# A change to a kernel

A Trainium2 kernel in raw Bass for eight cores. Each change is traced through the code before it is run; then its result is given, and at the end why.

## The inputs

From the reference program:

~~~python
kernel_name = 'mk_conv_seq_d2_conv_nhwc256_r4_4aea4e'
~~~

The reference program's inputs, by name, type and shape, before any split over the cores:

~~~text
x: float32 [32, 56, 56, 64]
L0_conv_kernel: float32 [3, 3, 64]
L1_conv_afno_w1: float32 [2, 16, 4, 32]
L1_conv_afno_b1: float32 [2, 16, 32]
L1_conv_afno_w2: float32 [2, 16, 32, 4]
L1_conv_afno_b2: float32 [2, 16, 4]
L1_conv_wq: float32 [64, 64]
L1_conv_bq: float32 [64]
L1_conv_wk: float32 [64, 64]
L1_conv_bk: float32 [64]
L1_conv_wv: float32 [64, 64]
L1_conv_bv: float32 [64]
L1_conv_lnk_g: float32 [8, 8]
L1_conv_lnk_b: float32 [8, 8]
L1_conv_lnv_g: float32 [8, 8]
L1_conv_lnv_b: float32 [8, 8]
L1_conv_wo: float32 [64, 64]
L1_conv_bo: float32 [64]
L1_conv_w_up: float32 [512, 64]
L1_conv_b_up: float32 [512]
L1_conv_w_down: float32 [64, 512]
L1_conv_b_down: float32 [64]
L1_conv_n1_g: float32 [64]
L1_conv_n1_b: float32 [64]
L1_conv_n2_g: float32 [64]
L1_conv_n2_b: float32 [64]
L1_conv_n3_g: float32 [64]
L1_conv_n3_b: float32 [64]
~~~

## The kernel

This version passes the check below. Parts that the changes do not touch are left out, as marked.

~~~python
from contextlib import ExitStack
import numpy as np
import concourse.bass as bass
import concourse.mybir as mybir
F32 = mybir.dt.float32
I32 = mybir.dt.int32
ALU = mybir.AluOpType
ACT = mybir.ActivationFunctionType
AX_X = mybir.AxisListType.X
B, H, W, C = 32, 56, 56, 64
CORES = 8
BC = B // CORES
PAIRS = BC // 2
TOK = H * W
KW = W // 2 + 1
FREQ = KW * H
NB, EXP, HEADS = 16, 8, 8
BS, DH = C // NB, C // HEADS
# ... lines 19 to 21 left out
EPS, LAM = 1e-5, 0.01
P = 128
BANK = 512
T2 = 2 * W
NT = H // 2
CH = 8 * W
NCH = TOK // CH
QUARTERS = [(0, 7), (7, 7), (14, 7), (21, 8)]
ZT_ORDER = (0, 2, 1, 3, 4, 5, 6, 7)
KW_JOBS = [j for k, n in QUARTERS for j in ((k, 4), (k + 4, n - 4))]
assert sum(n for _, n in QUARTERS) == KW
STEPS = [(n, b) for n in range(len(QUARTERS)) for b in range(2)]
# ... lines 34 to 40 stand in the diff
KV_BANKS = (7, 0, 1, 2, 3, 4, 5)
VT_DVE = (1, 3)
LN1_FROM = NCH - 2
XT_BANK = 0
DOWN_BANKS = {False: (7, 6, 7, 6, 7, 0, 1), True: (7, 6, 7, 6, 7, 6, 7)}
UP_FIRST = [1, 2, 3, 4, 5, 6, 1, 2] + [3, 4, 5, 1, 2, 3, 4, 5]
def whole_chunks(final):
    return range(2, NCH if final else LN1_FROM)
def up_banks(final):
    down, banks = DOWN_BANKS[final], list(UP_FIRST)
    for c in whole_chunks(final):
        banks += [down[c - 1]] + [1 + (6 * (c - 2) + i) % 5 for i in range(6)] + [down[c]]
    return banks if final else banks + [4, 1, 2, 3, 4, 1, 2, 3] + [4, 1, 2, 3, 4, 7, 2, 3]
UP_BANKS = {final: up_banks(final) for final in (False, True)}
# ... lines 55 to 58 left out
NEXT_BANKS = (5, 6)
# ... lines 60 to 63 left out
ZW = KW * 2
DW = 2 * ZW
KP = (KW + 1) // 2
HS = 64
TAPS = [(dy, dx) for dy in range(3) for dx in range(3) if (dy, dx) != (1, 1)]
def constants():
    def angle(a, b, n):
        return 2 * np.pi * ((np.outer(a, b)) % n) / n
    k_w, k_h, pos = np.arange(KW), np.arange(H), np.arange(W)
# ... lines 73 to 76 left out
    a = angle(pos, k_h, H)
    dft_h = np.empty((H, 2, 2, H))
# ... lines 79 to 96 left out
    def sum_to_first(n):
        rest, first = np.eye(n), np.zeros((n, n))
# ... lines 99 to 110 left out
def laid_out(w):
# ... lines 112 to 126 left out
    for n in range(NB):
        c, blk = n // 2, n % 2
        rows = slice(n * BS, (n + 1) * BS)
        cols = slice(n * BS - (c // 2) * 16, (n + 1) * BS - (c // 2) * 16)
# ... lines 131 to 174 left out
def build(nc, x, out, groups, places):
    ctx = ExitStack()
    with ctx:
        def sb(name, shape, dt=F32):
            return ctx.enter_context(nc.sbuf_tensor(name, shape, dt))
        stored = ctx.enter_context(nc.semaphore("stored"))
        sems = []
        def sem(name):
            s = ctx.enter_context(nc.semaphore(name))
            sems.append(s)
            return s
        big = sb("big", [P, 2 * 2 * UC * CH])
        used = groups["prep"].shape[1]
        group_sb = {"first": sb("first_w", list(groups["first"].shape)),
                    "second": sb("second_w", list(groups["second"].shape)), "kept": sb("kept_w", list(groups["kept"].shape)),
                    "prep": big[:, 0:used]}
        wt = {n: group_sb[group][0:shape[0], at:at + shape[1]] for n, (group, at, shape) in places.items()}
# ... lines 192 to 194 left out
        l1_w = sb("l1_w", [P, 2 * P])
        up_w = sb("up_w", [P, FF])
        col = {n: wt["w_cols"][:, i:i + 1] for i, n in enumerate(
            ["n1_g", "n1_b", "n2_g", "n2_b", "n3_g", "n3_b", "bq", "bk", "bv", "bo", "lnv_g", "lnv_b", "b_down"])}
        kv_w = sb("kv_w", [P, 2 * P])
        wo_v, wq_g, gc = sb("wo_v", [P, P]), sb("wq_g", [P, P]), sb("gc", [P, P])
        cb0, qb = sb("cb0", [P, 1]), sb("qb", [P, 1])
# ... lines 202 to 208 stand in the diff
        c1 = sb("c1", [P, NT * P])
        flat = sb("flat", [P, H * ZW])
        zw = flat[:, :].rearrange("p (k h r) -> p k h r", h=H, r=2)
        x3 = flat[:, 0:TOK]
        tk = sb("tk", [P, 2 * KP * P])
        tk_tile = tk[:, :].rearrange("p (t c) -> p t c", c=P)
        tk_part = tk[:, :].rearrange("p (k r c) -> p k r c", k=KP, c=P)
        parts = sb("parts", [P, 4 * FREQ])
        f_sb = parts[:, 0:2 * FREQ]
        f_mov = parts[:, 2 * FREQ:4 * FREQ].rearrange("p (b f) -> p b f", f=FREQ)
        ostage = sb("ostage", [P, TOK])
        diag = ostage[:, 0:(len(TAPS) + 1) * 32]
        u_sb = sb("u_sb", [P, U_SLOTS, CH])
        big = big[:, :].rearrange("p (n u t) -> p n u t", n=2, t=CH)
        f_hid = big
# ... lines 224 to 229 left out
        vhat = sb("vhat", [P, 3, 2, P])
        khat = sb("khat", [P, 3, 2, P + 2])
        sx = sb("sx", [P, 2 * KW * HS])
        spec = sx[:, :].rearrange("p (b k h) -> p b k h", b=2, h=HS)
        vw = sx[:, 0:2 * FREQ].rearrange("p (h k r) -> p h k r", h=H, r=2)
        sq = sb("sq", [P, 2, BANK])
        over = sq
        ln_sum, ln_std, ln_rstd = (sb("ln_" + n, [P, NT * 2]) for n in ("sum", "std", "rstd"))
        kv_sum, kv_std = (sb("kv_" + n, [P, 2, BANK // DH]) for n in ("sum", "std"))
        tap_p = sb("tap_p", [P, (NCH - NEXT_DVE) * CH])
        kv_rstd = sb("kv_rstd", [P, 4, BANK // DH])
        eps, gelu_ready = sb("eps", [P, 1]), sb("gelu_ready", [P, 1])
        ln_half, ln_prod = sb("ln_half", [P, NT * 2]), sb("ln_prod", [P, NT * 2])
        kv_masked, kvt = sb("kv_masked", [P, P]), sb("kvt", [P, P])
        t1 = sb("t1", [P, P])
        mix = sb("mix", [P, P])
        ps = ctx.enter_context(nc.psum_tensor("ps", [P, 8, BANK], F32))
        first_in, second_in, mid_in, top_in, low_in, prep_in, kept_in = (sem(n) for n in (
            "first_in", "second_in", "mid_in", "top_in", "low_in", "prep_in", "kept_in"))
        diag_out, conv_mm, conv_act, conv_done, eps_set, cols_out = (sem(n) for n in (
            "diag_out", "conv_mm", "conv_act", "conv_done", "eps_set", "cols_out"))
        w_mm, w_act, w_sel, w_fold_mm, fold_out = (sem(n) for n in (
            "w_mm", "w_act", "w_sel", "w_fold_mm", "fold_out"))
        ln1_mm, ln1_sq, ln1_sum, ln1_std, ln1_rstd, x_norm, dw_mm, dw_out, x_kept, w_cols_out = (sem(n) for n in (
            "ln1_mm", "ln1_sq", "ln1_sum", "ln1_std", "ln1_rstd", "x_norm", "dw_mm", "dw_out", "x_kept", "w_cols_out"))
        x_in, next_done, next_tap, next_pool = (sem(n) for n in (
# ... lines 256 to 263 stand in the diff
            "x4_mm", "ln3_sq", "ln3_sum", "ln3_out", "ut_mm", "down_mm", "res_out", "o_out"))
        kv_mm, kc_out, kv_sqd, kv_summed, kv_stdd, kv_rstdd, k_hat, kv_acc = (sem(n) for n in (
            "kv_mm", "kc_out", "kv_sqd", "kv_summed", "kv_stdd", "kv_rstdd", "k_hat", "kv_acc"))
        dc_in, zw_ready, kvt_ready, kv_chain, t1_mm, t1_out, mix_mm, mix_ready = (sem(n) for n in (
            "dc_in", "zw_ready", "kvt_ready", "kv_chain", "t1_mm", "t1_out", "mix_mm", "mix_ready"))
        m_in = [[sem(f"m_in{n}_{b}") for b in range(2)] for n in range(len(QUARTERS))]
        def bank(b, n, parts=P):
            return ps[0:parts, b, 0:n]
        def quarter(n):
            k, m = QUARTERS[n]
            return slice(k * H, (k + m) * H)
        def st_pairs(g):
            return range(2 * g, min(2 * g + 2, KP))
        def moved(b, ri, cols):
            return f_mov[ri:P:2, b, cols], f_sb[b * C:(b + 1) * C, ri * FREQ + cols.start:ri * FREQ + cols.stop]
        def frequencies(g):
            first, n = KW_JOBS[g]
            return (f_sb.rearrange("p (r k h) -> p k r h", r=2, h=H)[:, first:first + n],
                    bank(g, n * T2).rearrange("p (k r h) -> p k r h", r=2, h=H))
        def norm_values(eng, t, done):
            src, by = head_tiles(t, 1)
            eng.tensor_tensor(vhat[0:T2, t % 3, :, :].rearrange("p s (h d) -> p s h d", d=DH)[:, :, :, 1:],
# ... lines 286 to 291 left out
        def pair_rows(k):
            return HS + H if 2 * k + 1 < KW else H
        def inverse_banks(part):
            by_parity = [range(8 * part + odd, min(8 * part + 8, KW), 2) for odd in range(2)]
            order = sorted(range(2), key=lambda odd: by_parity[odd][-1])
            return [(odd, by_parity[odd], ST_BANKS[2 * part + odd]) for odd in order]
        def st_copy(k):
            rows, o = pair_rows(k), (k % 2) * 2 * P
            dst = tk_part[0:rows, k, :, :].rearrange("p r (g c) -> p g r c", c=16)
            src = ps[0:rows, ST_BANKS[k // 2], o:o + 2 * P].rearrange("p (g r c) -> p g r c", r=2, c=16)
            return dst, src
        def wait_shared(eng, even, odd, job):
            if job % 2 == 0:
                eng.wait_ge(even, job // 2 + 1)
            else:
                eng.wait_ge(odd, job // 2 + 1)
        def tap_area(t, row, n):
# ... lines 309 to 311 left out
            rows = xin[:, :].rearrange("p (h w) -> p h w", w=W)
            return (r0, r1, c0, c1), rows[:, r0 + dy - 1:r1 + dy - 1, c0 + dx - 1:c1 + dx - 1]
        def taps_from(row):
            all_pixels = TAPS.index((0, 1) if row else (2, 1))
            return [all_pixels] + [t for t in range(len(TAPS)) if t != all_pixels]
# ... lines 317 to 321 left out
        def tap_product(i, row, n, place):
            (r0, r1, c0, c1), _ = tap_area(taps_from(row)[i], row, n)
# ... lines 324 to 327 left out
        def conv_tap(dve, conv, i, row, n, done):
            to, before, src = tap_regions(conv, i, row, n)
            dve.scalar_tensor_tensor(to, src, tap_weight(i, row), before, ALU.mult, ALU.add).then_inc(done, 1)
        def squares_sum(dve, g, squares, summed):
            dve.tensor_reduce(ln_sum[0:T2, g * 8:(g + 1) * 8], squares.rearrange("p (n c) -> p n c", c=C), AX_X, ALU.add)\
               .then_inc(summed, 1)
        def deviations(act, first, last, done):
            at = slice(first * 8, last * 8)
            act.activation(ln_std[0:T2, at], ln_sum[0:T2, at], ACT.Sqrt, bias=eps[0:T2, :]).then_inc(done, 1)
        def inverses(dve, first, last, done):
            at = slice(first * 8, last * 8)
# ... lines 339 to 342 left out
        LN1_ORDER, LN1_BANKS = (6, 0, 1, 2, 3, 4, 5), (4, 5, 6, 0, 1, 2, 3)
        PREP_BANK, FOLD_BANK = 7, 4
# ... lines 345 to 347 left out
        def first_sync(sp):
            sp.dma_start(group_sb["first"][:, :], groups["first"]).then_inc(first_in, 16)
            for row, n, arrived in X_PARTS:
                at = slice(row * W, (row + n) * W)
                sp.dma_start(xin[:, at], x[0, :, at]).then_inc(arrived, 16)
            sp.dma_start(group_sb["second"][:, :], groups["second"]).then_inc(second_in, 16)
            sp.dma_start(group_sb["prep"][:, :], groups["prep"]).then_inc(prep_in, 16)
# ... lines 355 to 360 stand in the diff
            pool.wait_ge(second_in, 16)
            pool.tensor_tensor(y_b[:, :], col["b_down"], col["n3_b"], ALU.add)
            pool.tensor_scalar(dc_b[:, :], col["n1_b"], float(np.sqrt(W)), None, ALU.mult)
            pool.tensor_scalar(dc_s[:, :], col["n1_b"], float(np.sqrt(TOK)), None, ALU.mult)
            pool.wait_ge(kept_in, 16)
            pool.tensor_scalar(shrink_lo[:, :], wt["b_l2"][:, :], -1.0, -LAM, ALU.mult, ALU.add)
            pool.tensor_scalar(over_b[:, :], wt["b_l2"][:, :], -LAM, None, ALU.add)
            for n in ("r_lnk_g", "r_lnk_b"):
                last = pool.tensor_tensor(wt[n][:, :], wt[n][:, :], wt["k_head_mask"][:, :], ALU.mult)
            last.then_inc(cols_out, 1)
        def first_tensor(pe):
            def conv_taps(which):
                for t in which:
                    for c in range(4):
                        row = 8 * (PE_BLOCK + c)
# ... lines 376 to 381 left out
                        for r in range(4):
                            lanes = slice(32 * r, 32 * r + 32)
                            to = ps[32 * c:32 * c + 32, r, 0:CH].rearrange("p (h w) -> p h w", w=W)[:, r0:r1, c0:c1]
                            mm = pe.matmul(to, diag[lanes, (t + 1) * 32:(t + 2) * 32], src[lanes],
                                           start=(t < 0), stop=(t == len(TAPS) - 1))
                if t == len(TAPS) - 1:
                    mm.then_inc(conv_mm, 1)
            def centre_tiled():
                pe.wait_ge(prep_in, 16)
                pe.wait_ge(conv_act, 4)
                for s in range(4):
                    for r in range(4):
                        for c in range(4):
                            lanes = slice(32 * c, 32 * c + 32)
                            mm = pe.matmul(ps[0:T2, c, s * P:(s + 1) * P], conv_place(r)[lanes, s * T2:(s + 1) * T2],
                                           wt["k_centre4"][lanes, r * P:(r + 1) * P], start=(r == 0), stop=(r == 3))
                            if s == r == 3:
                                mm.then_inc(ln1_mm, 1)
            def centre(i):
                pe.wait_ge(second_in, 16)
                pe.wait_ge(conv_done, len(TAPS) * (1 if LN1_ORDER[i] == 6 else 2))
                for s in range(4):
                    t = 4 * LN1_ORDER[i] + s
                    mm = pe.matmul(ps[0:T2, LN1_BANKS[i], s * P:(s + 1) * P], x1[:, t * T2:(t + 1) * T2],
                                   wt["k_centre"][:, :], start=True, stop=True)
                mm.then_inc(ln1_mm, 1)
            def rows_dft(i):
                pe.wait_ge(x_norm, i + 1)
                pe.wait_ge(x_kept, i + 1)
                for s in range(4):
                    mm = pe.matmul(ps[:, LN1_BANKS[i], s * DW:(s + 1) * DW], tk_tile[0:T2, 4 * LN1_ORDER[i] + s, :],
                                   wt["k_dft_w"][:, :], start=True, stop=True)
                mm.then_inc(dw_mm, 1)
            def weight_products():
# ... lines 416 to 421 left out
                for u in range(UC):
                    mm = pe.matmul(ps[:, PREP_BANK, 3 * P + 3 + u:3 * P + 4 + u], wt["w_up"][:, u * P:(u + 1) * P],
                                   wt["w_n3_b0"][:, :], start=True, stop=True)
                mm.then_inc(w_mm, 1)
            def folded_weights():
                pe.wait_ge(w_act, 2)
                pe.wait_ge(w_sel, 2)
                pe.wait_ge(dw_out, LN1_BANKS.index(FOLD_BANK) + 1)
# ... lines 430 to 450 left out
        def first_scalar(act):
# ... lines 452 to 456 left out
            def square(i):
                act.wait_ge(ln1_mm, i + 1)
# ... lines 459 to 462 left out
            def keep(i):
                g = LN1_ORDER[i]
                act.wait_ge(ln1_mm, i + 1)
                act.activation(c1[0:T2, g * BANK:(g + 1) * BANK], bank(LN1_BANKS[i], BANK, T2), ACT.Copy).then_inc(x_kept, 1)
# ... lines 467 to 485 left out
            def weight_scales():
# ... lines 487 to 490 left out
                act.activation(cb0[:, :], col["bo"], ACT.Identity, bias=col["n2_b"]).then_inc(w_act, 1)
# ... lines 492 to 526 left out
        def first_vector(dve):
# ... lines 528 to 539 left out
            def weight_copies():
                biases = wt["w_cols"][:, KV_BIASES:KV_BIASES + 2]
                dve.wait_ge(w_mm, 1)
                dve.tensor_tensor(kvb_col[:, :], ps[:, PREP_BANK, 3 * P:3 * P + 2], biases, ALU.add).then_inc(w_cols_out, 1)
# ... lines 544 to 550 left out
                for n, chosen in enumerate((k_sel, v_sel)):
# ... lines 552 to 555 left out
            dve.tensor_tensor(diag[:, 32:].rearrange("p (t c) -> p t c", c=32),
                              wt["k_eye32"].unsqueeze(1).broadcast_to([P, len(TAPS), 32]),
                              wt["w_conv"].unsqueeze(2).broadcast_to([P, len(TAPS), 32]), ALU.mult).then_inc(diag_out, 1)
            dve.wait_ge(low_in, 16)
            for i, (row, n) in enumerate(DVE_ROWS):
                for t in range(len(TAPS)):
# ... lines 562 to 564 left out
                    if t or i:
                        dve.wait_ge(conv_done, i * len(TAPS) + t)
# ... lines 567 to 584 left out
            dve.tensor_copy(gc[:, :], ps[:, FOLD_BANK, 2 * P:3 * P])
            dve.tensor_copy(wo_v[:, :], ps[:, FOLD_BANK, 3 * P:4 * P])
            dve.scalar_tensor_tensor(wq_g[:, :], wt["k_image_first"][:, :], qb[:, :], ps[:, PREP_BANK, 0:P], ALU.mult, ALU.add)\
               .then_inc(fold_out, 1)
        gk, bk = wt["r_lnk_g"], wt["r_lnk_b"]
        def pair_programs(pair):
# ... lines 591 to 596 stand in the diff
            st_act, st_dve, vt_act, vt_dve, v_dve, v_pool = (sem(f"{n}_{pair}") for n in (
                "st_act", "st_dve", "vt_act", "vt_dve", "v_dve", "v_pool"))
            x4_kept, ln3_guess, ln3_rstd, u_act, u_dve, up_mm, gelu_out = (sem(f"{n}_{pair}") for n in (
                "x4_kept", "ln3_guess", "ln3_rstd", "u_act", "u_dve", "up_mm", "gelu_out"))
            def last_up(held, before):
                return before - banks[:before][::-1].index(held)
            def wait_values(eng, t):
                on_dve = sum(job <= t for job in VALUES_DVE)
                if t in VALUES_DVE:
# ... lines 606 to 614 stand in the diff
                if c in RELU_DVE[step]:
                    eng.wait_ge(relu_dve, on_dve)
                else:
                    eng.wait_ge(relu_act, job + 1 - on_dve)
            def wait_u(eng, c):
                if c < U_ACT:
                    eng.wait_ge(u_act, c + 1)
                else:
                    eng.wait_ge(u_dve, c + 1 - U_ACT)
            def wait_u_slot(eng, c):
                if c >= U_SLOTS:
                    eng.wait_ge(up_mm, 2 * UC * (c - U_SLOTS + 1))
                    eng.wait_ge(res_out, groups_done + c - U_SLOTS + 1)
            def ln1_product(pe, x1_next, g):
                if g == 0:
                    pe.wait_ge(next_done, len(TAPS))
                if g < 2:
                    pe.wait_ge(o_out, groups_done + LN1_FROM - 1)
                if g == NEXT_DVE:
                    pe.wait_ge(next_pool, len(TAPS))
                if g >= 2:
                    pe.wait_ge(next_out, g - 1)
                for s in range(4):
                    t = 4 * g + s
                    mm = pe.matmul(ps[0:T2, NEXT_BANKS[g % 2], s * P:(s + 1) * P], x1_next[:, t * T2:(t + 1) * T2],
                                   wt["k_centre"][:, :], start=True, stop=True)
                mm.then_inc(next_mm, 1)
# ... lines 642 to 656 left out
            DW_BANKS = (2, 3, 4, 7, 5)
            def row_transform(pe, g):
# ... lines 659 to 661 left out
                for s in range(4):
                    mm = pe.matmul(ps[:, DW_BANKS[g % 5], s * DW:(s + 1) * DW], tk_tile[0:T2, 4 * g + s, :],
                                   wt["k_dft_w"][:, :], start=True, stop=True)
                mm.then_inc(next_dw_mm, 1)
# ... lines 666 to 670 left out
            def pair_sync(sp):
                if not final:
                    sp.wait_ge(conv_mm, 1)
                    sp.wait_ge(conv_done, len(DVE_ROWS) * len(TAPS))
                    sp.dma_start(xin[:, :], x[pair + 1, :, :]).then_inc(x_in, 16)
                for n in range(len(QUARTERS)):
                    sp.wait_ge(f_act, n + 1)
                    sp.wait_ge(f_dve, n + 1)
                    for b in range(2):
                        for ri in range(2):
                            sp.dma_start(*moved(b, ri, quarter(n))).then_inc(m_in[n][b], 16)
                for c, n in STORES:
                    at = slice(c * CH, (c + n) * CH)
                    sp.wait_ge(o_out, groups_done + c + n)
                    sp.dma_start(out[pair, :, at], ostage[:, at]).then_inc(stored, 16)
            def pair_tensor(pe):
                pe.wait_ge(spectrum_copied, NT // 4)
                for g in ZT_ORDER:
                    first, n = KW_JOBS[g]
                    if pair > 0 and g == DOWN_BANKS[False][NCH - 1]:
                        pe.wait_ge(o_out, groups_done)
                    if pair == 0 and g == FOLD_BANK:
                        pe.wait_ge(fold_out, 1)
                    for i, k in enumerate(range(first, first + n)):
                        mm = pe.transpose(ps[0:T2, g, i * P:(i + 1) * P], flat[:, k * T2:(k + 1) * T2], eye[:, :])
                    mm.then_inc(zt_mm, 1)
                if pair == 0:
                    pe.wait_ge(kept_in, 16)
                for g, (first, n) in enumerate(KW_JOBS):
                    wait_shared(pe, zt_act, zt_dve, g)
                    for i, k in enumerate(range(first, first + n)):
                        mm = pe.matmul(ps[:, g, i * T2:(i + 1) * T2], tk_tile[0:T2, k, :],
                                       wt["k_dft_h"][:, :], start=True, stop=True)
                    mm.then_inc(dh_mm, 1)
                def layer1(step, sub):
                    n, b = STEPS[step]
                    cols = QUARTERS[n][1] * H
# ... lines 708 to 744 stand in the diff
                            o, at = ((k % 2) * 2 + b) * P, (b * KW + 2 * k) * HS
# ... lines 746 to 762 stand in the diff
                    wait_shared(pe, st_act, st_dve, 2 * part + 1)
                    last = [ks[-1] for _, ks, _ in inverse_banks(part)]
                    for i in range(4):
                        for ri, name in enumerate(("k_idft_re", "k_idft_im")):
                            for odd in range(2):
                                k = 8 * part + 2 * i + odd
                                if k < KW:
                                    rows = slice(odd * HS, odd * HS + H)
                                    mm = pe.matmul(ps[:, ST_BANKS[2 * part + odd], i * T2:(i + 1) * T2],
                                                   tk_part[rows, k // 2, ri, :], wt[name][rows, :],
                                                   start=(ri == 0), stop=(ri == 1))
                                    if ri == 1 and k in last:
                                        mm.then_inc(ih_mm, 1)
                pe.wait_ge(v_out, steps_done + 8)
                def rows_back(g):
                    for s in range(4):
                        t = 4 * g + s
                        mm = pe.matmul(ps[0:DW, g, s * P:(s + 1) * P], sx[:, t * DW:(t + 1) * DW], wt["k_centre"][:, :],
                                       start=True, stop=True)
                    mm.then_inc(vt_mm, 1)
                def image_rows(g):
                    if g in VT_DVE:
                        pe.wait_ge(vt_dve, VT_DVE.index(g) + 1)
# ... lines 786 to 789 left out
                def kv(t):
# ... lines 791 to 794 left out
                    for s in range(2):
                        at = (2 * t + s) * T2
                        mm = pe.matmul(ps[0:T2, held, s * 2 * P:(s + 1) * 2 * P], x3[:, at:at + T2],
                                       kv_w[:, :], start=True, stop=True)
                    mm.then_inc(kv_mm, 1)
                def keep_busy(n):
                    for _ in range(n):
                        pe.matmul(bank(7, 2 * P), wt["k_centre"][:, :], wt["w_down"][:, 0:2 * P], start=True, stop=True)
                def kv_products(t):
# ... lines 804 to 807 left out
                    for s in range(2):
                        mm = pe.matmul(bank(6, P + 2), vhat[0:T2, t % 3, s, :], khat[0:T2, t % 3, s, :],
                                       start=(t == 0 and s == 0), stop=(t == KV_JOBS - 1 and s == 1))
                    mm.then_inc(kv_acc, 1)
                for t in range(NT // 4 + 5):
# ... lines 813 to 816 left out
                    if t >= 5:
# ... lines 818 to 820 left out
                        for s in range(4):
                            mm = pe.transpose(ps[:, g, s * T2:(s + 1) * T2], tk_tile[0:T2, 4 * g + s, :],
                                              eye[0:T2, 0:T2])
                        mm.then_inc(x3_mm, 1)
# ... lines 825 to 834 left out
                pe.wait_ge(kvt_ready, pair + 1)
                pe.matmul(bank(0, P), kvt[:, :], wo_v[:, :], start=True, stop=True).then_inc(t1_mm, 1)
                keep_busy(1)
                pe.wait_ge(t1_out, pair + 1)
                pe.matmul(bank(1, P), wq_g[:, :], t1[:, :], start=True, stop=True).then_inc(mix_mm, 1)
                keep_busy(1)
                def u_transposes(c):
# ... lines 842 to 844 left out
                    for s in range(4):
                        mm = pe.transpose(ps[:, XT_BANK, s * T2:(s + 1) * T2], tk_tile[0:T2, 4 * c + s, :],
                                          eye[0:T2, 0:T2])
                    mm.then_inc(ut_mm, 1)
                pe.wait_ge(mix_ready, pair + 1)
                for g in range(NT // 4):
                    for s in range(4):
                        mm = pe.matmul(ps[0:T2, g, s * P:(s + 1) * P], x3[:, (4 * g + s) * T2:(4 * g + s + 1) * T2], mix[:, :],
                                       start=True, stop=True)
                    mm.then_inc(x4_mm, 1)
                u_transposes(0)
                def up(c, jobs):
                    for j in jobs:
                        job, (u, b) = c * 2 * UC + j, divmod(j, 2)
                        if banks[job] in banks[:job]:
                            pe.wait_ge(gelu_out, last_up(banks[job], job))
                        elif banks[job] < NT // 4:
                            pe.wait_ge(x4_kept, banks[job])
# ... lines 863 to 868 left out
                        rows = slice(b * C, (b + 1) * C)
                        pe.matmul(bank(banks[job], CH), up_w[rows, u * P:(u + 1) * P], u_sb[rows, c % U_SLOTS, :],
                                  start=True, stop=True).then_inc(up_mm, 1)
                def down(c, u):
# ... lines 873 to 880 left out
                    for b in range(2):
                        mm = pe.matmul(ps[b * C:(b + 1) * C, down_banks[c], 0:CH],
                                       wt["w_down"][:, u * C:(u + 1) * C], m_hid[:, c % 2, 2 * u + b, :],
                                       start=(u == 0), stop=(u == UC - 1))
                    if u == UC - 1:
                        mm.then_inc(down_mm, 1)
# ... lines 887 to 889 left out
                for half in range(2):
# ... lines 891 to 893 left out
                    if half == 0:
                        u_transposes(2)
                for c in whole_chunks(final):
# ... lines 897 to 901 left out
                for c in range(whole_chunks(final)[-1] + 1, NCH):
                    for half in range(2):
                        us = (2 * half, 2 * half + 1)
                        for u in us:
                            up(c, (2 * u, 2 * u + 1))
                        if half == 0 and c + 1 < NCH:
                            u_transposes(c + 1)
                        if (c, half) == (LN1_FROM, 0) and not final:
                            pe.wait_ge(ln3_out, groups_done + NT // 4)
                        for u in us:
                            if (c - LN1_FROM) * UC + u in range(NT // 4) and not final:
# ... lines 913 to 916 left out
                for u in range(UC if final else UC - 1):
                    down(NCH - 1, u)
                if not final:
# ... lines 920 to 924 left out
            def pair_scalar(act):
                for g in range(0, 8, 2):
                    first, n = KW_JOBS[g]
                    act.wait_ge(zt_mm, steps_done + ZT_ORDER.index(g) + 1)
                    act.activation(tk_tile[0:T2, first:first + n, :],
                                   bank(g, n * P, T2).rearrange("p (k c) -> p k c", c=P), ACT.Copy).then_inc(zt_act, 1)
                for g in range(0, 8, 2):
                    act.wait_ge(dh_mm, steps_done + g + 1)
# ... lines 933 to 966 stand in the diff
                    act.wait_ge(vt_mm, groups_done + g + 1)
                    act.activation(tk[0:DW, g * BANK:(g + 1) * BANK], bank(g, BANK, DW), ACT.Copy).then_inc(vt_act, 1)
                rows_copy(0)
                rows_copy(2)
                def kv_square(t):
# ... lines 972 to 981 left out
                def kv_deviation(t):
# ... lines 983 to 985 left out
                    act.activation(kv_std[0:T2, t % 2, :], kv_sum[0:T2, t % 2, :], ACT.Sqrt, bias=eps[0:T2, :])\
# ... lines 987 to 1029 left out
                for c in range(NCH):
# ... lines 1031 to 1034 left out
                    for j in range(2 * UC):
                        job = c * 2 * UC + j
                        act.wait_ge(up_mm, job + 1)
                        act.activation(m_hid[:, c % 2, j, :], bank(banks[job], CH), ACT.Gelu,
                                       bias=up_b[:, j // 2:j // 2 + 1]).then_inc(gelu_out, 1)
                        g = (c - LN1_FROM) * UC + (j - 3) // 2
                        if not final and j % 2 == 1 and 0 <= g < NT // 4:
                            ln1_square(act, g)
                if not final:
# ... lines 1044 to 1047 left out
            def pair_vector(dve):
                if pair == 0:
                    dve.wait_ge(cols_out, 1)
                for g in range(1, 8, 2):
                    first, n = KW_JOBS[g]
                    dve.wait_ge(zt_mm, steps_done + ZT_ORDER.index(g) + 1)
                    dve.tensor_copy(tk_tile[0:T2, first:first + n, :],
                                    bank(g, n * P, T2).rearrange("p (k c) -> p k c", c=P)).then_inc(zt_dve, 1)
                dve.wait_ge(dh_mm, steps_done + 1)
                dve.tensor_scalar(ps[:, 0, 0:1], ps[:, 0, 0:1], dc_s[:, :], None, ALU.add).then_inc(dc_in, 1)
                for g in range(1, 8, 2):
                    dve.wait_ge(dh_mm, steps_done + g + 1)
# ... lines 1060 to 1095 stand in the diff
                for part in range(4):
                    for i, (_, ks, held) in enumerate(inverse_banks(part)):
                        at = slice(ks[0], ks[-1] + 1, 2)
                        rows = vw[:, :, at, :].rearrange("p h k r -> p k h r")
                        dve.wait_ge(ih_mm, steps_done + 2 * part + i + 1)
                        dve.tensor_tensor(rows, bank(held, len(ks) * T2).rearrange("p (k h r) -> p k h r", h=H, r=2),
                                          zw[:, at, :, :], ALU.add).then_inc(v_out, 1)
# ... lines 1103 to 1105 left out
                def kv_squares_sum(t):
# ... lines 1107 to 1109 left out
                    dve.tensor_reduce(kv_sum[0:T2, t % 2, :],
                                      kv_sq[0:T2, t % 4, :].rearrange("p (n c) -> p n c", c=DH), AX_X, ALU.add)\
# ... lines 1112 to 1124 left out
                for t in range(NT // 4 + 2):
                    if t < len(VT_DVE):
                        rows_copy(VT_DVE[t])
                    if t < NT // 4:
                        dve.wait_ge(iw_mm, groups_done + t + 1)
                        dve.tensor_tensor(bank(t, BANK, T2), bank(t, BANK, T2), c1[0:T2, t * BANK:(t + 1) * BANK],
                                          ALU.add).then_inc(x2_out, 1)
# ... lines 1132 to 1158 left out
                dve.wait_ge(kv_chain, pair + 1)
                dve.scalar_tensor_tensor(kvt[:, :], bk[:, :], ps[:, 6, P:P + 1], kv_masked[:, :],
                                         ALU.mult, ALU.add).then_inc(kvt_ready, 1)
                dve.wait_ge(t1_mm, pair + 1)
                dve.tensor_copy(t1[:, :], bank(0, P)).then_inc(t1_out, 1)
                dve.wait_ge(mix_mm, pair + 1)
                dve.tensor_tensor(mix[:, :], bank(1, P), gc[:, :], ALU.add).then_inc(mix_ready, 1)
# ... lines 1166 to 1168 left out
                def ln3_inverses(batch):
                    first, last = LN3_BATCHES[batch]
                    at = slice(first * 8, last * 8)
                    half, y, prod = (a[0:T2, at] for a in (ln_half, ln_rstd, ln_prod))
                    guesses = batch * (2 + 3 * NEWTON_STEPS - 1)
                    dve.wait_ge(ln3_sum, groups_done + last)
                    dve.tensor_scalar(half, ln_sum[0:T2, at], EPS, -0.5, ALU.add, ALU.mult).then_inc(ln3_guess, 1)
                    dve.wait_ge(ln3_guess, guesses + 1)
                    dve.tensor_scalar(y.bitcast(I32), half.bitcast(I32), -0.5, float(0x5f3759df - 0x40400000),
                                      ALU.mult, ALU.add).then_inc(ln3_guess, 1)
                    for step in range(NEWTON_STEPS):
                        done = guesses + 2 + 3 * step
                        dve.wait_ge(ln3_guess, done)
                        dve.tensor_tensor(prod, half, y, ALU.mult).then_inc(ln3_guess, 1)
# ... lines 1183 to 1200 left out
                def output(c):
# ... lines 1202 to 1204 left out
                    dve.tensor_tensor(ostage[:, at], bank(down_banks[c], CH), ostage[:, at], ALU.add).then_inc(o_out, 1)
# ... lines 1206 to 1217 left out
                for c in range(NCH):
                    if U_ACT < c + 1 < NCH and (final or c not in whole_chunks(final)):
                        u_copy(c + 1)
                    if not final:
                        for t in range(taps_done, taps_done + NEXT_TAPS[c]):
                            if t == 0:
                                dve.wait_ge(x_in, 16)
# ... lines 1225 to 1227 left out
                            if c in whole_chunks(final) and t == taps_done:
                                u_copy(c + 1)
                        taps_done += NEXT_TAPS[c]
                    if c >= 1 and (final or c < LN1_FROM):
                        output(c - 1)
                    if not final:
# ... lines 1234 to 1237 left out
                                ln1_squares_sum(dve, (c - LN1_FROM) * UC + u)
                if not final:
                    dve.wait_ge(next_std, 1)
                    inverses(dve, 0, NT // 4, next_rstd)
                    dve.wait_ge(next_rstd, 1)
                    for g in range(NT // 4):
# ... lines 1244 to 1254 stand in the diff
                            pool.wait_ge(next_pool, t)
# ... lines 1256 to 1261 stand in the diff
                        .then_inc(ones_out, 1)
                for t in range(KV_JOBS):
                    pool.wait_ge(kv_rstdd, jobs_done + t + 1)
                    pool.wait_ge(kc_out, jobs_done + t + 1)
                    if t >= 3:
# ... lines 1267 to 1272 left out
                def residual(c):
                    if c == 0 and pair > 0:
                        pool.wait_ge(stored, 16 * len(STORES) * pair)
                    wait_u(pool, c)
                    pool.tensor_scalar(ostage[:, c * CH:(c + 1) * CH], u_sb[:, c % U_SLOTS, :], col["n3_g"], y_b[:, :],
                                       ALU.mult, ALU.add).then_inc(res_out, 1)
# ... lines 1279 to 1281 left out
        programs = [pair_programs(pair) for pair in range(PAIRS)]
        all_sems = range(sems[0].num, sems[-1].num + 1)
        assert len(all_sems) == len(sems)
        with nc.Block() as block:
            @block.sync
            def _(sp):
                first_sync(sp)
                for pair_sync, _, _, _, _ in programs:
# ... lines 1290 to 1292 left out
            def _(pe):
                first_tensor(pe)
                for _, pair_tensor, _, _, _ in programs:
                    pair_tensor(pe)
            @block.scalar
            def _(act):
                first_scalar(act)
                for _, _, pair_scalar, _, _ in programs:
                    pair_scalar(act)
            @block.vector
            def _(dve):
# ... lines 1304 to 1307 left out
            def _(pool):
# ... lines 1309 to 1327 left out
~~~

## The check

Each version is built for the chip and then run in the instruction-level simulator with its race detector on. The run must end, and the outputs must be finite and agree with the reference within bounds. A version can fail by a data race, a semaphore race, a deadlock, NaN or inf, wrong values, a read of memory that it has not written, or a refusal by the build. The simulator fills memory that was never written with NaN and refuses most reads of bytes that still belong to an earlier tile.

## Change 1, to the kernel above

~~~diff
--- before.py
+++ after.py
@@ -34,7 +34,13 @@
 HC = 2 * NB * HID // P
 ROW_TILES = P // 32
 CHUNK_OF = [2 * (j % ROW_TILES) + j // ROW_TILES for j in range(HC)]
-ST_BANKS = [(len(STEPS) * HC + g) % 6 for g in range(6)] + [6, 7]
+LAST_STEP = len(STEPS) - 1
+def l1_bank(step, j):
+    return (step + j) % 8
+def l2_bank(step):
+    return l1_bank(step + 1, 0)
+ST_BANKS = [l1_bank(LAST_STEP, j) for j in range(2, HC)] + [l2_bank(LAST_STEP - 1), l2_bank(LAST_STEP)]
+POOL_TAPS_FIRST = 5
 UC = FF // P
 KV_JOBS = NT // 2
 KV_AHEAD, KV_LAG = 6, 6
@@ -202,7 +208,7 @@
         y_b = sb("y_b", [P, 1])
         kvb_col = sb("kvb_col", [P, 2])
         up_b = sb("up_b", [P, UC])
-        shrink_lo, over_b = sb("shrink_lo", [P, 1]), sb("over_b", [P, 1])
+        shrink_lo, over_b, less_both = (sb(n, [P, 1]) for n in ("shrink_lo", "over_b", "less_both"))
         dc_b, dc_s = sb("dc_b", [P, 1]), sb("dc_s", [P, 1])
         xin = sb("xin", [P, TOK])
         x1 = sb("x1", [P, TOK])
@@ -256,8 +262,8 @@
             "x_in", "next_done", "next_tap", "next_pool"))
         next_mm, next_out, next_sq, next_sum, next_std, next_rstd, next_norm, next_dw_mm, next_dw_out = (sem(n) for n in (
             "next_mm", "next_out", "next_sq", "next_sum", "next_std", "next_rstd", "next_norm", "next_dw_mm", "next_dw_out"))
-        zt_mm, dh_mm, over_out, spec_out, st_mm, ih_mm, v_out = (sem(n) for n in (
-            "zt_mm", "dh_mm", "over_out", "spec_out", "st_mm", "ih_mm", "v_out"))
+        zt_mm, dh_mm, over_out, below_out, spec_out, spec_last, st_mm, ih_mm, v_out = (sem(n) for n in (
+            "zt_mm", "dh_mm", "over_out", "below_out", "spec_out", "spec_last", "st_mm", "ih_mm", "v_out"))
         vt_mm, iw_mm, x2_out, ln2_sq, ln2_sum, ln2_std, ln2_rstd, ln2_out, x3_mm, x3_out, ones_out = (sem(n) for n in (
             "vt_mm", "iw_mm", "x2_out", "ln2_sq", "ln2_sum", "ln2_std", "ln2_rstd", "ln2_out", "x3_mm", "x3_out", "ones_out"))
         x4_mm, ln3_sq, ln3_sum, ln3_out, ut_mm, down_mm, res_out, o_out = (sem(n) for n in (
@@ -355,6 +361,7 @@
             sp.dma_start(group_sb["kept"][:, :], groups["kept"]).then_inc(kept_in, 16)
         def first_gpsimd(pool):
             pool.memset(eps[:, :], EPS).then_inc(eps_set, 1)
+            pool.memset(less_both[:, :], -2 * LAM)
             pool.memset(vhat[:, :, :, :], 1.0)
             pool.memset(khat[:, :, :, :], 1.0)
             pool.memset(spec[:, :, :, H:HS], 0.0)
@@ -591,6 +598,7 @@
             final = pair == PAIRS - 1
             banks, down_banks = UP_BANKS[final], DOWN_BANKS[final]
             groups_done, jobs_done, steps_done = pair * (NT // 4), pair * KV_JOBS, pair * len(STEPS)
+            shrunk = pair * LAST_STEP
             spectrum_copied = next_dw_out if pair else dw_out
             zt_act, zt_dve, f_act, f_dve, relu_act, relu_dve, l1_mm, l2_mm = (sem(f"{n}_{pair}") for n in (
                 "zt_act", "zt_dve", "f_act", "f_dve", "relu_act", "relu_dve", "l1_mm", "l2_mm"))
@@ -606,9 +614,9 @@
                     eng.wait_ge(v_dve, on_dve)
                 else:
                     eng.wait_ge(v_pool, t + 1 - on_dve)
-            def wait_hid_slot(eng, step, half):
+            def wait_hid_slot(eng, step):
                 if step >= 2:
-                    eng.wait_ge(l2_mm, 2 * (step - 2) + half + 1)
+                    eng.wait_ge(l2_mm, step - 1)
             def wait_relu(eng, job):
                 step, c = divmod(job, HC)
                 on_dve = sum(len(chunks) for chunks in RELU_DVE[:step]) + sum(d <= c for d in RELU_DVE[step])
@@ -708,37 +716,40 @@
                     if sub == 0:
                         pe.wait_ge(m_in[n][b], 32 * (pair + 1))
                     for g in range(ROW_TILES):
-                        job = step * HC + sub * ROW_TILES + g
-                        if job < 6:
-                            wait_shared(pe, f_act, f_dve, job)
+                        j = sub * ROW_TILES + g
+                        if step == 0:
+                            wait_shared(pe, f_act, f_dve, j)
+                        elif j < HC - 1:
+                            wait_relu(pe, (step - 1) * HC + j + 1)
+                        elif step == 1:
+                            wait_relu(pe, 0)
                         else:
-                            wait_relu(pe, job - 6)
+                            pe.wait_ge(below_out, shrunk + step - 1)
                         rows = slice(32 * g, 32 * g + 32)
-                        pe.matmul(bank(job % 6, cols), l1_w[rows, sub * P:(sub + 1) * P], f_mov[rows, b, quarter(n)],
+                        pe.matmul(bank(l1_bank(step, j), cols), l1_w[rows, sub * P:(sub + 1) * P], f_mov[rows, b, quarter(n)],
                                   start=True, stop=True).then_inc(l1_mm, 1)
                 def layer2(step, half):
                     cols = QUARTERS[STEPS[step][0]][1] * H
-                    if half == 0 and step < 2:
-                        wait_shared(pe, f_act, f_dve, 6 + step)
-                    elif half == 0:
-                        pe.wait_ge(spec_out, steps_done + step - 1)
+                    if half == 0 and step < LAST_STEP:
+                        wait_relu(pe, (step + 1) * HC)
                     for last in (2, 3):
                         wait_relu(pe, step * HC + half * ROW_TILES + last)
                     for q in range(ROW_TILES):
                         j = half * ROW_TILES + q
                         c = CHUNK_OF[j]
-                        mm = pe.matmul(ps[32 * q:32 * q + 32, 6 + step % 2, 0:cols],
+                        mm = pe.matmul(ps[32 * q:32 * q + 32, l2_bank(step), 0:cols],
                                        wt["w_l2"][:, c * 32:(c + 1) * 32], f_hid[:, step % 2, j, 0:cols],
                                        start=(half == 0), stop=(half == 1))
-                    mm.then_inc(l2_mm, 1)
+                    if half == 1:
+                        mm.then_inc(l2_mm, 1)
                 def spectrum_transposes(g):
                     if g < 6:
-                        job = len(STEPS) * HC - 6 + g
-                        wait_relu(pe, job)
-                        last = min(max(2 * k + 1 for k in st_pairs(g)), KW - 1)
-                        pe.wait_ge(spec_out, steps_done + max(i + 1 for i, (n, _) in enumerate(STEPS) if QUARTERS[n][0] <= last))
-                    else:
-                        pe.wait_ge(spec_out, steps_done + len(STEPS))
+                        wait_relu(pe, LAST_STEP * HC + 2 + g)
+                    last = min(max(2 * k + 1 for k in st_pairs(g)), KW - 1)
+                    steps = max(i + 1 for i, (n, _) in enumerate(STEPS) if QUARTERS[n][0] <= last)
+                    pe.wait_ge(spec_out, shrunk + min(steps, LAST_STEP))
+                    if steps > LAST_STEP:
+                        pe.wait_ge(spec_last, pair + 1)
                     for k in st_pairs(g):
                         n = pair_rows(k)
                         for b in range(2):
@@ -746,17 +757,14 @@
                             mm = pe.transpose(ps[0:n, ST_BANKS[g], o:o + P], sx[:, at:at + n], eye[:, :])
                     mm.then_inc(st_mm, 1)
                 for step in range(len(STEPS)):
-                    layer1(step, 0)
+                    for sub in range(2):
+                        layer1(step, sub)
                     if step >= 1:
-                        layer2(step - 1, 1)
-                    layer1(step, 1)
-                    if step == len(STEPS) - 1:
-                        for g in range(2):
-                            spectrum_transposes(g)
-                    layer2(step, 0)
-                spectrum_transposes(2)
-                layer2(len(STEPS) - 1, 1)
-                for g in range(3, 8):
+                        for half in range(2):
+                            layer2(step - 1, half)
+                for half in range(2):
+                    layer2(LAST_STEP, half)
+                for g in range(8):
                     spectrum_transposes(g)
                 for part in range(4):
                     wait_shared(pe, st_act, st_dve, 2 * part)
@@ -933,34 +941,39 @@
                     if g == 0:
                         act.wait_ge(dc_in, pair + 1)
                     act.activation(*frequencies(g), ACT.Copy).then_inc(f_act, 1)
-                def hidden(step, half):
+                def hidden(step):
                     cols = QUARTERS[STEPS[step][0]][1] * H
-                    wait_hid_slot(act, step, half)
-                    for c in range(half * ROW_TILES, (half + 1) * ROW_TILES):
+                    wait_hid_slot(act, step)
+                    for c in range(HC):
                         if c not in RELU_DVE[step]:
                             job = step * HC + c
                             act.wait_ge(l1_mm, job + 1)
-                            act.activation(f_hid[:, step % 2, c, 0:cols], bank(job % 6, cols), ACT.Relu,
+                            act.activation(f_hid[:, step % 2, c, 0:cols], bank(l1_bank(step, c), cols), ACT.Relu,
                                            bias=wt["b_l1"][:, CHUNK_OF[c]:CHUNK_OF[c] + 1]).then_inc(relu_act, 1)
                 def above(step):
-                    cols = QUARTERS[STEPS[step][0]][1] * H
-                    act.wait_ge(l2_mm, 2 * step + 2)
+                    n, b = STEPS[step]
+                    first, count = QUARTERS[n]
                     if step >= 2:
-                        act.wait_ge(spec_out, steps_done + step - 1)
-                    act.activation(over[:, step % 2, 0:cols], bank(6 + step % 2, cols), ACT.Relu,
-                                   bias=over_b[:, :]).then_inc(over_out, 1)
+                        act.wait_ge(spec_out, shrunk + step - 1)
+                    if step < LAST_STEP:
+                        act.wait_ge(below_out, shrunk + step + 1)
+                        act.activation(over[:, step % 2, 0:count * H].rearrange("p (k h) -> p k h", h=H),
+                                       spec[:, b, first:first + count, 0:H], ACT.Relu, bias=less_both[:, :]).then_inc(over_out, 1)
+                    else:
+                        act.wait_ge(l2_mm, step + 1)
+                        act.activation(over[:, step % 2, 0:count * H], bank(l2_bank(step), count * H), ACT.Relu,
+                                       bias=over_b[:, :]).then_inc(over_out, 1)
                 def spectrum_copies(g):
                     act.wait_ge(st_mm, steps_done + g + 1)
                     for k in st_pairs(g):
                         cp = act.activation(*st_copy(k), ACT.Copy)
                     cp.then_inc(st_act, 1)
                 for step in range(len(STEPS)):
-                    hidden(step, 0)
+                    hidden(step)
                     if step >= 1:
                         above(step - 1)
-                    hidden(step, 1)
+                above(LAST_STEP)
                 spectrum_copies(0)
-                above(len(STEPS) - 1)
                 for g in range(2, 8, 2):
                     spectrum_copies(g)
                 def rows_copy(g):
@@ -1060,36 +1073,42 @@
                     dve.tensor_copy(*frequencies(g)).then_inc(f_dve, 1)
                 dve.wait_ge(zt_mm, steps_done + 1)
                 dve.tensor_scalar(zw[:, 0, :, 0], zw[:, 0, :, 0], dc_b[:, :], None, ALU.add).then_inc(zw_ready, 1)
-                def hidden(step, half):
+                def hidden(step):
                     cols = QUARTERS[STEPS[step][0]][1] * H
-                    wait_hid_slot(dve, step, half)
-                    for c in range(half * ROW_TILES, (half + 1) * ROW_TILES):
+                    wait_hid_slot(dve, step)
+                    for c in range(HC):
                         if c in RELU_DVE[step]:
                             job = step * HC + c
                             dve.wait_ge(l1_mm, job + 1)
-                            dve.tensor_scalar(f_hid[:, step % 2, c, 0:cols], bank(job % 6, cols),
+                            dve.tensor_scalar(f_hid[:, step % 2, c, 0:cols], bank(l1_bank(step, c), cols),
                                               wt["b_l1"][:, CHUNK_OF[c]:CHUNK_OF[c] + 1], 0.0, ALU.add, ALU.max)\
                                .then_inc(relu_dve, 1)
-                def shrink(step):
+                def below(step):
                     n, b = STEPS[step]
                     first, count = QUARTERS[n]
+                    dve.wait_ge(l2_mm, step + 1)
+                    dve.tensor_scalar(spec[:, b, first:first + count, 0:H],
+                                      bank(l2_bank(step), count * H).rearrange("p (k h) -> p k h", h=H),
+                                      shrink_lo[:, :], None, ALU.subtract).then_inc(below_out, 1)
+                def shrink_last():
+                    n, b = STEPS[LAST_STEP]
+                    first, count = QUARTERS[n]
                     src, above = (a.rearrange("p (k h) -> p k h", h=H) for a in (
-                        bank(6 + step % 2, count * H), over[:, step % 2, 0:count * H]))
-                    dve.wait_ge(over_out, steps_done + step + 1)
+                        bank(l2_bank(LAST_STEP), count * H), over[:, LAST_STEP % 2, 0:count * H]))
+                    dve.wait_ge(over_out, steps_done + LAST_STEP + 1)
                     dve.scalar_tensor_tensor(spec[:, b, first:first + count, 0:H], src, shrink_lo[:, :], above,
-                                             ALU.subtract, ALU.min).then_inc(spec_out, 1)
+                                             ALU.subtract, ALU.min).then_inc(spec_last, 1)
                 def spectrum_copies(g):
                     dve.wait_ge(st_mm, steps_done + g + 1)
                     for k in st_pairs(g):
                         cp = dve.tensor_copy(*st_copy(k))
                     cp.then_inc(st_dve, 1)
                 for step in range(len(STEPS)):
-                    hidden(step, 0)
-                    hidden(step, 1)
+                    hidden(step)
                     if step >= 1:
-                        shrink(step - 1)
+                        below(step - 1)
+                shrink_last()
                 spectrum_copies(1)
-                shrink(len(STEPS) - 1)
                 for g in range(3, 8, 2):
                     spectrum_copies(g)
                 dve.wait_ge(zw_ready, pair + 1)
@@ -1244,11 +1263,9 @@
                         ln1_norm(dve, g)
                 output(NCH - 1)
             def pair_gpsimd(pool):
-                if not final:
+                def next_taps(taps):
                     rows = (8 * NEXT_DVE, H - 8 * NEXT_DVE)
-                    pool.wait_ge(x_in, 16)
-                    pool.wait_ge(ln1_mm, LN1_BANKS.index(0))
-                    for t in range(len(TAPS)):
+                    for t in taps:
                         to, before, src = tap_regions(x1, t, *rows)
                         product = tap_product(t, *rows, tap_p[:, :])
                         if t:
@@ -1256,6 +1273,19 @@
                         pool.tensor_scalar(product, src, tap_weight(t, rows[0]), None, ALU.mult).then_inc(next_tap, 1)
                         pool.wait_ge(next_tap, t + 1)
                         pool.tensor_tensor(to, before, product, ALU.add).then_inc(next_pool, 1)
+                if not final:
+                    pool.wait_ge(x_in, 16)
+                    pool.wait_ge(ln1_mm, LN1_BANKS.index(0))
+                    next_taps(range(POOL_TAPS_FIRST))
+                for step in range(LAST_STEP):
+                    n, b = STEPS[step]
+                    first, count = QUARTERS[n]
+                    part = spec[:, b, first:first + count, 0:H]
+                    pool.wait_ge(over_out, steps_done + step + 1)
+                    pool.tensor_tensor(part, part, over[:, step % 2, 0:count * H].rearrange("p (k h) -> p k h", h=H), ALU.min)\
+                        .then_inc(spec_out, 1)
+                if not final:
+                    next_taps(range(POOL_TAPS_FIRST, len(TAPS)))
                 for t in range(NT // 4):
                     pool.wait_ge(iw_mm, groups_done + t + 1)
                     pool.memset(tk[0:T2, t * BANK:(t + 1) * BANK].rearrange("p (n c) -> p n c", c=C)[:, :, 0:1], 1.0)\
~~~

### Trace

1. Hunks in order.
 - Constants: `LAST_STEP` = 7, `l1_bank(step, j)` = (step+j)%8, `l2_bank(step)` = (step+1)%8, new `ST_BANKS`, `POOL_TAPS_FIRST` = 5.
 - SBUF: `less_both` [P,1].
 - Semaphores: `below_out`, `spec_last`.
 - `first_gpsimd`: memset of `less_both` to -2·LAM.
 - `shrunk` = 7·pair; `wait_hid_slot` now waits `l2_mm` at step-1.
 - PE: `layer1` over eight banks, `layer2` with one increment per step, transposes after all steps.
 - ACT: `hidden` over all eight chunks, `above` reads `spec` instead of PSUM.
 - DVE: `below` for steps 0..6, `shrink_last` for step 7.
 - Pool: taps split 5 + 3, with a min on `spec` for steps 0..6 between them.

2. Bank table. `CHUNK_OF` and the 8-bank schedule go with HC = 8. Step 0 uses banks 0..7. Step 1 uses 1..7,0, and `layer2(0)` uses bank 1. Step 2 uses 2..7,0,1, and `layer2(1)` uses 2. Step 7 uses 7,0,1..6, `layer2(6)` uses 7 and `layer2(7)` uses 0. `ST_BANKS` = [1,2,3,4,5,6,7,0], all distinct.

3. Does each `layer1` write wait for its bank's last reader? In step s, j<7, the bank (s+j)%8 was last written as (s-1, j+1), and `wait_relu(pe, (step - 1) * HC + j + 1)` is that read. For j=7 the bank is (s-1)%8, which held l1(s-1,0) and then l2(s-2). `below_out >= shrunk + step - 1` means `below(s-2)` has finished: s=2 needs 1, s=7 needs 6. At s=1 no l2 precedes, and `wait_relu(pe, 0)` covers bank 0. At step 0, `wait_shared(pe, f_act, f_dve, j)` covers bank j; j=7 asks `f_dve` for 4, from g=1,3,5,7. The `dc_in` write to bank 0 precedes the ACT copy g=0. Closed.

4. Does `layer2` find its bank free? `layer2(s)`, s<7, uses l1(s+1,0)'s bank and waits `wait_relu(pe, (step + 1) * HC)`. `layer2(7)` uses bank 0, held by l1(7,1). Its waits are for chunks 2 and 3. Chunk 1 is also an operand in `f_hid` read by the same half, so the bank needs no completion beyond the one its data already needs. `RELU_DVE` is left out; if chunks 2 and 3 sit on different engines, the in-order queues cover 0 and 1. That set is not altered, and no printed line breaks it.

5. Accumulation and tiles. The two halves now run back to back into four 32-partition quadrants, `start=(half == 0)`. The Trainium skill (PSUM) puts the zero region at bank × quadrant, so the four starts do not clear one another. No other matmul enters that bank between halves. Within one step the row tiles of `layer1` go to consecutive distinct banks, so there different row tiles do not meet in one bank; from step to step the waits of item 3 order them.

6. Counts. `l2_mm` rises once per step. `wait_hid_slot` at step 2 asks 1 (`layer2(0)`), at step 7 asks 6 (`layer2(5)`), the previous users of the slot. `below` asks step+1 and the last `above` asks 8. `below_out` and `spec_out` receive seven increments per pair, matching `shrunk`; `over_out` gets eight, matching `steps_done`; `spec_last` gets one, matching `pair + 1`. Each new semaphore has a single incrementing engine. The new `sem()` calls fall inside `sems`, so the contiguous-range assertion holds.

7. Is there a cycle? PE: L1(0), L1(1), L2(0), L1(2), L2(1), and so on. ACT: hidden(0), hidden(1), above(0), hidden(2). DVE: hidden(0), hidden(1), below(0), hidden(2). L2(0) needs the relus of step 0 and relu(1,0), available during hidden(1). below(0) then runs, releasing above(0) and L1(2,7). hidden(2) needs `l2_mm` 1, already there. Middle, s=4: above(3), issued after hidden(4), needs below(3) and `spec_out` 2; Pool gives 2 after above(1). Last: L1(7,7) needs below(5), which DVE issues after hidden(6); L2(6) needs relu(7,0); below(6), above(6), above(7), then `shrink_last`. above(7) needs `spec_out` 6, and Pool's step 5 needs only above(5). No cycle.

8. Could Pool's first taps block this? They need `x_in`, whose DMA waits `conv_mm` and `conv_done`, and `ln1_mm` at 3, all from the opening phase. `PAIRS` = 2, so only pair 0 does taps. The second batch starts at t=5 with `next_pool` at 5, already reached by t=4. Total remains eight, as the `next_pool` wait in `ln1_product` asks. Taps 5..7 wait for nothing but Pool's own work and step 6. Closed.

9. Data in `spec`. `below(step)` writes its slice; ACT waits `below_out` shrunk+step+1, reads it, and increments `over_out`. Pool waits `over_out` and does the in-place min. DVE write to Pool read is ordered through ACT. Slices are disjoint per step. The transposes wait: g=0 last=3, two steps; g=1 last=7, four; g=3 last=15, six; g=5 last=23, eight, hence `spec_out` 7 plus `spec_last`. All eight groups precede the inverse matmuls, so DVE's `vw` overwrite of `sx`, behind `ih_mm`, follows every Pool write and PE read.

10. Transpose banks. g<6 waits relu job 56+2+g, bank 1+g. g=6 uses bank 7: `spec_out` 7 implies `below(6)` has read it. g=7 uses bank 0: `spec_last` comes after both ACT's and DVE's reads. The inverse writes `ST_BANKS[2*part+odd]` after the copies of those groups.

11. The `over` slots alias `sq`. above(step) reuses slot step%2 after `spec_out` step-1, which is Pool's read of step-2. Slot 1 at step 7 waits for 6, Pool's step 5. Later LN2 squares in `sq` come behind PE work that waited `spec_out` 7 and `spec_last`. In pair 1, above(0) waits on a DVE increment issued after DVE's earlier sums. Closed.

12. Who orders `less_both` before ACT's read? The memset has no increment of its own. Pool raises `cols_out` with its last opening instruction, DVE waits `cols_out` at the start of pair 0, and ACT waits DVE's `below_out`. The Trainium skill (GPSIMD reference) says an instruction completes when all eight cores are done, and the TensorE page makes each Q7 strict FIFO, so that later completion covers the memset on every core.

13. Values. `shrink_lo` = -b-LAM, so `below` gives v+LAM with v = l2+b. Relu of that minus 2·LAM is relu(v-LAM), and the min is the former soft threshold, up to one fp32 rounding. Step 7 keeps the old form.

14. Legality. Pool touches only SBUF: `spec` and `over`. `below` has one PSUM tensor and a pointer scalar. ACT's bias is [P,1], and widths are at most 8·56 = 448. Inputs share starting partition 0. SBUF growth is one [P,1] tensor; the full sum cannot be formed.

15. Weighing. No fault is established. The riskiest new access is Pool's in-place min on `spec` beside ACT and DVE, closed by `pool.wait_ge(over_out, steps_done + step + 1)` behind `act.wait_ge(below_out, shrunk + step + 1)`. The residual risk is in left-out lines such as `RELU_DVE`. The forecast is a pass.

Verdict before the run: it passes the check (chance of passing: 88 in 100).

### Result

The version was refused by the build.

~~~text
AssertionError: tensor_tensor on nc.gpsimd: min with in0 dt.float32, in1 dt.float32 and out dt.float32 has no Pool-engine datapath: with a floating-point out the Pool engine runs only pow, or add, subtract and mult on floating-point inputs (neuron-cc: NCC_IBIR766 "the Pool engine only supports pow/add/subtract/mult for float TensorTensor", or NCC_IXCG966 / NCC_IXCG083 when in0 is a 32- or 64-bit integer); use nc.vector.tensor_tensor
  line 1353, in kernel: build(nc, x, out, groups, places)
  line 1337, in build: @block.gpsimd
  line 1341, in _: pair_gpsimd(pool)
  line 1285, in pair_gpsimd: pool.tensor_tensor(part, part, over[:, step % 2, 0:count * H].rearrange("p (k h) -> p k h", h=H), ALU.min)\
~~~

## Trying a fix

The message refuses `ALU.min` in `pool.tensor_tensor` at line 1285: with a float32 out the Pool engine runs only pow, or add, subtract and mult. The change added that line. Step 14 checked only where the operands lie. The repair must give Pool an arithmetic form of the threshold. With v = l2+b, min(v+LAM, relu(v-LAM)) equals min(v+LAM, 0) + relu(v-LAM), since at most one term is nonzero. `below` can clamp at 0.0 in its second scalar operation, but the clamped slice no longer gives `above` v-LAM. ACT must therefore read the PSUM bank with `over_b`, still after `below_out`. `layer1` must then wait for `over_out`, the bank's new last reader, and `less_both` goes. Moving the min to nc.vector would also be legal, but would undo the transfer to Pool. No other printed Pool line uses min.

~~~diff
--- before.py
+++ after.py
@@ -209,5 +209,5 @@
         kvb_col = sb("kvb_col", [P, 2])
         up_b = sb("up_b", [P, UC])
-        shrink_lo, over_b, less_both = (sb(n, [P, 1]) for n in ("shrink_lo", "over_b", "less_both"))
+        shrink_lo, over_b = sb("shrink_lo", [P, 1]), sb("over_b", [P, 1])
         dc_b, dc_s = sb("dc_b", [P, 1]), sb("dc_s", [P, 1])
         xin = sb("xin", [P, TOK])
@@ -362,5 +362,4 @@
         def first_gpsimd(pool):
             pool.memset(eps[:, :], EPS).then_inc(eps_set, 1)
-            pool.memset(less_both[:, :], -2 * LAM)
             pool.memset(vhat[:, :, :, :], 1.0)
             pool.memset(khat[:, :, :, :], 1.0)
@@ -725,5 +724,5 @@
                             wait_relu(pe, 0)
                         else:
-                            pe.wait_ge(below_out, shrunk + step - 1)
+                            pe.wait_ge(over_out, steps_done + step - 1)
                         rows = slice(32 * g, 32 * g + 32)
                         pe.matmul(bank(l1_bank(step, j), cols), l1_w[rows, sub * P:(sub + 1) * P], f_mov[rows, b, quarter(n)],
@@ -958,10 +957,8 @@
                     if step < LAST_STEP:
                         act.wait_ge(below_out, shrunk + step + 1)
-                        act.activation(over[:, step % 2, 0:count * H].rearrange("p (k h) -> p k h", h=H),
-                                       spec[:, b, first:first + count, 0:H], ACT.Relu, bias=less_both[:, :]).then_inc(over_out, 1)
                     else:
                         act.wait_ge(l2_mm, step + 1)
-                        act.activation(over[:, step % 2, 0:count * H], bank(l2_bank(step), count * H), ACT.Relu,
-                                       bias=over_b[:, :]).then_inc(over_out, 1)
+                    act.activation(over[:, step % 2, 0:count * H], bank(l2_bank(step), count * H), ACT.Relu,
+                                   bias=over_b[:, :]).then_inc(over_out, 1)
                 def spectrum_copies(g):
                     act.wait_ge(st_mm, steps_done + g + 1)
@@ -1090,5 +1087,5 @@
                     dve.tensor_scalar(spec[:, b, first:first + count, 0:H],
                                       bank(l2_bank(step), count * H).rearrange("p (k h) -> p k h", h=H),
-                                      shrink_lo[:, :], None, ALU.subtract).then_inc(below_out, 1)
+                                      shrink_lo[:, :], 0.0, ALU.subtract, ALU.min).then_inc(below_out, 1)
                 def shrink_last():
                     n, b = STEPS[LAST_STEP]
@@ -1283,5 +1280,5 @@
                     part = spec[:, b, first:first + count, 0:H]
                     pool.wait_ge(over_out, steps_done + step + 1)
-                    pool.tensor_tensor(part, part, over[:, step % 2, 0:count * H].rearrange("p (k h) -> p k h", h=H), ALU.min)\
+                    pool.tensor_tensor(part, part, over[:, step % 2, 0:count * H].rearrange("p (k h) -> p k h", h=H), ALU.add)\
                         .then_inc(spec_out, 1)
                 if not final:
~~~

Pool now runs a float add, which the message allows, and the threshold keeps its value. The new wait asks `over_out` for step-1 in the pair, given by `above(step-2)`, which ACT issues after `hidden(step-1)` and whose inputs PE has already issued, so no cycle forms. Group 6 of the transposes has `spec_out` 7 behind `above(6)`. A race that the build refusal hid, perhaps through a left-out line, remains the main risk. Chance of passing: 84 in 100.

The patched version passed the check.

The run confirms that the build takes Pool's float add and that the outputs agree with the reference; the patched version was not run on a chip. The patch cures the fault. It gives up ACT's read of `spec` and the bank's release right after `below`: `layer1` now waits for ACT's read too. No run tested that new `over_out` wait alone, so its need is argued, not proven.

## Why change 1 failed

The rule comes from the message: whether the Pool engine can run a `tensor_tensor` depends on the ALU operation together with the dtypes, apart from where the operands lie or how they are ordered. Here `sb` gives `spec` and `sq`, which `over` aliases, its default `F32`. Before the change the min stood in DVE's `scalar_tensor_tensor`, and the printed Pool `tensor_tensor` calls used only `ALU.add` and `ALU.mult`.

On a chip. The build refuses this version, so no program exists and nothing reaches a chip.

The trace in hindsight. Step 14 went wrong: "Legality. Pool touches only SBUF: `spec` and `over`." For Pool it checked the memory and took for granted that the engine has the operation. Step 9 had already named "the in-place min", and step 15 called it the riskiest new access, yet both asked only about ordering.

The printed code gave a reason to ask, since the diff moves `ALU.min` from one engine to another. Which operations the new engine has was then to be looked up in the build's rule.

Step 15 placed the residual risk in left-out lines such as `RELU_DVE`, while the deciding line was printed in full. Step 13's algebra holds, and the patched version rests on the same threshold. Its pass supports the eight-bank schedule and most counts, which it keeps. It does not test step 3's release of the j=7 bank by `below_out`, because the patched version waits for `over_out` there.

To carry over. When a change moves elementwise work onto the Pool engine, check the ALU operation together with the dtypes of both inputs and the output, as well as the memory it touches. By this message, a `tensor_tensor` there with a floating-point output may be pow, or add, subtract or mult on floating-point inputs, and nothing else; min is one of the operations refused.
